# A change to a kernel

A Trainium2 kernel in raw Bass. Each change is traced through the code before it is run; then its result is given, and at the end why.

## The inputs

The reference program's inputs, by name, type and shape:

~~~text
x: float32 [32, 64, 512]
ctx_4096: float32 [32, 64, 512]
g_xattn: float32 [1]
g_ffn: float32 [1]
L0_xattn_Wq: float32 [4096, 512]
L0_xattn_Wk: float32 [1024, 512]
L0_xattn_Wv: float32 [1024, 512]
L0_xattn_Wd: float32 [512, 4096]
L0_ffn_qweight: int32 [512, 384]
L0_ffn_weight_scale: float32 [512, 1]
L0_ffn_weight_zero_point: float32 [512, 1]
L0_ffn_bias: float32 [512]
~~~

## The kernel

This version passes the check below. Parts that the changes do not touch are left out, as marked.

~~~python
from contextlib import ExitStack
import concourse.bass as bass
from concourse import mybir
F32 = mybir.dt.float32
F16 = mybir.dt.float16
BF16 = mybir.dt.bfloat16
I32 = mybir.dt.int32
ALU = mybir.AluOpType
ACT = mybir.ActivationFunctionType
AX = mybir.AxisListType
P = 128
B, S, D = 32, 64, 512
HEADS, GROUPS, DK = 32, 8, 128
HPG = HEADS // GROUPS
KC = D // P
TOKENS = B * S
BT = 512
# ... lines 18 to 24 stand in the diff
WARM_UP = (3, 3)
LN_EPS = 1e-5
XN_SCALE = 2.0 ** 8
W_BOUND = 2.0 ** 15
Q_SCALE = 2.0 ** -12
K_SCALE = 2.0 ** -15
P_SCALE = 2.0 ** 10
AV_SCALE = 2.0 ** -10
SCORE_UNSCALE = 1.0 / (XN_SCALE * W_BOUND * Q_SCALE * W_BOUND * W_BOUND * K_SCALE) * DK ** -0.5
Y_UNSCALE = 1.0 / (W_BOUND * W_BOUND * K_SCALE * W_BOUND)
MASKED = -3.0e38
RSQRT_MAGIC = 0x5F3759DF
BOUND_BITS = float(65 << 23)
FACTOR_BITS = float(204 << 23)
NORMS = ((1, 0), (1, 1), (2, 0), (1, 2), (2, 1), (1, 3), (2, 2), (2, 3))
# ... lines 40 to 42 left out
def build(nc, x, ctxT, wqT, wkT, wvT, wdT, g_x, g_f, qw, w_scale, w_zero, bias, out):
    with ExitStack() as stack:
        def sb(name, shape, dt=F32):
            return stack.enter_context(nc.sbuf_tensor(name, shape, dt))
        def bank(name):
            return stack.enter_context(nc.psum_tensor(name, [P, BT], F32))
        def sem(name):
            return stack.enter_context(nc.semaphore(name))
        kept_q = nc.dram_tensor("kept_q", [GROUPS, P, 2 * HPG * KC * DK], F16).ap()
        kept_k = nc.dram_tensor("kept_k", [GROUPS, P, 2 * KC * DK], F16).ap()
        kept_v = nc.dram_tensor("kept_v", [GROUPS, P, 2 * KC * DK], F16).ap()
        kept_d = nc.dram_tensor("kept_d", [GROUPS, P, 2 * HPG * D], F16).ap()
        xacc = sb("xacc", [P, 3, TILES, D])
        xT = sb("xT", [P, 2, 2, KC, BT], F16)
        cT = sb("cT", [P, 2, 2, KC, BT], F16)
        raw_q = sb("raw_q", [P, 2, HPG, KC, DK])
        raw_k = sb("raw_k", [P, 2, KC, DK])
        raw_v = sb("raw_v", [P, 2, KC, DK])
        raw_d = sb("raw_d", [P, 2, HPG, D])
        wq = sb("wq", [P, 2, 2, HPG, KC, DK], F16)
# ... lines 63 to 74 stand in the diff
        ff_raw = raw_q[:, 0, :, :, :].rearrange("p h k n -> p (h k n)")[:, 0:3 * D].bitcast(I32).rearrange(
            "p (c n) -> p c n", c=3)
        ff_int = raw_d[:, 0, :, :].bitcast(I32)
        xs = raw_q[:, 1, :, :, :].rearrange("p h k n -> p h (k n)")
        wd_last = raw_d[:, 1, :, :].rearrange("p h n -> p (h n)").bitcast(F16).rearrange(
            "p (c h n) -> p c h n", c=2, h=HPG)
        ff_w = sb("ff_w", [P, KC, D], F16)
        ff_rows = sb("ff_rows", [P, 3, D])
        ZERO_ROW, SCALE_ROW, BIAS_ROW = range(3)
        xn = sb("xn", [P, TILES, D])
        xh = sb("xh", [P, TILES, 2, D], F16)
        junk = sb("junk", [P, 2 * D], BF16)
        ident = sb("ident", [P, P], F16)
# ... lines 88 to 96 stand in the diff
        w_ss = sb("w_ss", [P, 6])
        w_exp = sb("w_exp", [P, 4], I32)
        w_pow = sb("w_pow", [P, GROUPS + 1, 4])
        w_mul = sb("w_mul", [P, GROUPS + 1, 4])
        w_prod = sb("w_prod", [P, 2, GROUPS])
        c_ss = sb("c_ss", [P, 2])
        c_exp = sb("c_exp", [P, 1], I32)
        c_pow = sb("c_pow", [P, BLOCKS])
        c_mul = sb("c_mul", [P, BLOCKS])
        c_both = sb("c_both", [P, 2, BLOCKS])
        f_score = sb("f_score", [P, STEPS])
        f_y = sb("f_y", [P, STEPS])
        bn = sb("bn", [P, TILES, 6])
        mv = sb("mv", [P, TILES, 2])
# ... lines 111 to 117 left out
        x_sum = sb("x_sum", [P, BLOCKS * TILES])
        pa = [bank("pa0"), bank("pa1")]
        py = [bank("py0"), bank("py1")]
        av = [bank("av0"), bank("av1")]
        ps = bank("ps")
        pp = bank("pp")
# ... lines 124 to 137 left out
        const_0 = sem("const_0")
        const_ok = sem("const_ok")
        tanh_ok = sem("tanh_ok")
        tgy_ok = sem("tgy_ok")
        w_ss_ok, w_nm, w_exp_ok, w_mul_ok, w_pow_ok = [
            sem(s) for s in ("w_ss_ok", "w_nm", "w_exp_ok", "w_mul_ok", "w_pow_ok")]
        c_ss_ok, c_nm, c_exp_ok, c_mul_ok, c_pow_ok, c_both_ok = [
            sem(s) for s in ("c_ss_ok", "c_nm", "c_exp_ok", "c_mul_ok", "c_pow_ok", "c_both_ok")]
# ... lines 146 to 157 left out
        q_mm, q_hi, q_lo = sem("q_mm"), sem("q_hi"), sem("q_lo")
        k_mm, k_hi, k_lo = sem("k_mm"), sem("k_hi"), sem("k_lo")
        v_mm, v_hi, v_lo = sem("v_mm"), sem("v_hi"), sem("v_lo")
        s_mm, s_masked = sem("s_mm"), sem("s_masked")
        max_ok, shifted, exp_ok = sem("max_ok"), sem("shifted"), sem("exp_ok")
        sum_ok, inv_ok, norm_ok = sem("sum_ok"), sem("inv_ok"), sem("norm_ok")
        p_hi, p_lo = sem("p_hi"), sem("p_lo")
        pT_mm, pT_ok = sem("pT_mm"), sem("pT_ok")
        av_mm, av_hi, av_lo = sem("av_mm"), sem("av_hi"), sem("av_lo")
        y_mm, y_ok = sem("y_mm"), sem("y_ok")
        ffw_int, ffw_ok = sem("ffw_int"), sem("ffw_ok")
        row_ok = sem("row_ok")
        f_mm, f_scaled = sem("f_mm"), sem("f_scaled")
        xb_ok, xr_ok = sem("xb_ok"), sem("xr_ok")
        out_pool, out_dve = sem("out_pool"), sem("out_dve")
        def wait(eng, s, count):
            if count > 0:
                eng.wait_ge(s, count)
        def loads(g):
# ... lines 177 to 182 stand in the diff
            if s == 1:
                return 3 if col == 0 else 4
            return s + 3
        def squares_done(s):
            return 4 + 6 * s if s < GROUPS else 4 + 6 * (GROUPS - 1) + 2
        def squares_before(s):
            return 0 if s == 0 else squares_done(s - 1) + (2 if s >= 3 else 0)
        def norm_step(tb):
            return 6 if tb == 0 else 4
        def norm_of(n):
            g, tb = n % GROUPS, n // GROUPS
            if g == norm_step(tb) and tb < BLOCKS - 1:
                return NORMS.index((1, tb + 1))
            if g == 0 and tb > 0:
# ... lines 197 to 205 left out
        LAST = STEPS - 1
        LATE = tuple(range((BLOCKS - 2) * TILES, (BLOCKS - 1) * TILES))
        def ffn_of(n):
            g, tb = n % GROUPS, n // GROUPS
            if g == 1 and 0 < tb < BLOCKS - 1:
# ... lines 211 to 216 left out
        def _(sp):
            def load_qkv(g):
# ... lines 219 to 222 left out
                sp.dma_start(raw_q[:, par, :, :, :],
                             wqT[g].rearrange("p (h k n) -> p h k n", h=HPG, k=KC)).then_inc(wq_ld[par], 16)
# ... lines 225 to 232 left out
            def load_d(g):
# ... lines 234 to 236 left out
                sp.dma_start(raw_d[:, g % 2, :, :],
                             wdT[g].rearrange("p (h n) -> p h n", h=HPG)).then_inc(wd_ld[g % 2], 16)
# ... lines 239 to 272 left out
            def duplicate_v(m):
                sp.wait_ge(v_hi, m + 1)
                sp.wait_ge(v_lo, m + 1)
                for half in range(2):
                    for src in range(2):
                        sp.dma_start(v_dup[half * S:(half + 1) * S, m % 2, src::2, :, :],
                                     v_nat[src * S:(src + 1) * S, :, :, :]).then_inc(v_dup_ld[m % 2], 16)
            def load_block(tb):
                wait(sp, stored, 16 * TILES * (tb - 2))
# ... lines 282 to 302 left out
            for half in range(2):
                sp.dma_start(raw_q[:, 0, 2 * half:2 * half + 2, :, :].rearrange("p h k n -> p (h k n)"),
                             wqT[0][:, half * 2 * D:(half + 1) * 2 * D]).then_inc(wq0_ld[half], 16)
# ... lines 306 to 316 left out
            for n in range(STEPS):
# ... lines 318 to 326 left out
                if g == 1 and tb + 1 < BLOCKS:
# ... lines 328 to 333 left out
                        load_d(g + 2)
                if GROUPS <= m + 1 < STEPS:
                    back_qkv(m + 1)
                if m < STEPS:
                    duplicate_v(m)
                if ffn_of(n) is not None:
                    for t in range(ffn_of(n) * TILES, (ffn_of(n) + 1) * TILES):
                        store(t)
            for t in LATE + FFN_DVE:
                store(t)
            sp.wait_ge(stored, 16 * BLOCKS * TILES)
        @block.gpsimd
        def _(pool):
# ... lines 347 to 360 stand in the diff
                    pool.tensor_tensor(cT[:, tb % 2, LO, kc, :], c_raw[:, kc, :], cT[:, tb % 2, HI, kc, :],
                                       ALU.subtract).then_inc(c_lo, 1)
            scaled = 0
            def weight_lo(out, raw, hi, scale, done):
                nonlocal scaled
                scaled += 1
                pool.tensor_scalar(raw, raw, scale, None, ALU.mult).then_inc(w_scaled, 1)
                pool.wait_ge(w_scaled, scaled)
                pool.tensor_tensor(out, raw, hi, ALU.subtract).then_inc(done, 1)
            def split_wd(g, h):
                pool.wait_ge(wd_hi, 4 * g + h + 1)
                weight_lo(wd[:, LO, h, :], raw_d[:, g % 2, h, :], wd[:, HI, h, :], w_mul[:, g + 1, 3:4], wd_lo)
            def split_wk(g):
                pool.wait_ge(wk_hi, g + 1)
                pool.wait_ge(wk_lo, g)
                weight_lo(wk[:, g % 2, LO, :, :], raw_k[:, g % 2, :, :], wk[:, g % 2, HI, :, :], w_mul[:, g, 1:2], wk_lo)
            def split_wv(g):
                pool.wait_ge(wv_hi, g + 1)
                pool.wait_ge(wv_lo, g)
                weight_lo(wv[:, g % 2, LO, :, :], raw_v[:, g % 2, :, :], wv[:, g % 2, HI, :, :], w_mul[:, g, 2:3], wv_lo)
            def ln_lo(t):
                pool.wait_ge(x_hi, t + 1)
                pool.tensor_tensor(xh[:, t % TILES, LO, :], xn[:, t % TILES, :], xh[:, t % TILES, HI, :],
                                   ALU.subtract).then_inc(x_lo, 1)
            def ln_rstd(call):
# ... lines 386 to 392 left out
                for i in range(3):
                    y = rs[:, i, :]
                    chained(pool.tensor_tensor(rs_t[:, :], y, y, ALU.mult))
                    chained(pool.tensor_tensor(rs_t[:, :], rs_t[:, :], half_var[:, :], ALU.mult))
                    chained(pool.tensor_scalar(rs_t[:, :], rs_t[:, :], 1.5, 1.0 if i < 2 else XN_SCALE,
                                               ALU.add, ALU.mult))
                    chained(pool.tensor_tensor(rs[:, i + 1, :] if i < 2 else rstd[:, :], rs_t[:, :], y, ALU.mult))
            def residual(t):
                if t == 0:
                    pool.wait_ge(row_ok, 3)
                pool.wait_ge(xn_ok, TILES * NORMS.index((2, t // TILES)) + t % TILES + 1)
                pool.tensor_tensor(acc(t), acc(t), ff_rows[:, BIAS_ROW, :], ALU.add).then_inc(xb_ok, 1)
            def ffn_add(t):
                pool.wait_ge(xr_ok, t + 1)
# ... lines 407 to 413 stand in the diff
            for n in range(STEPS):
                g, tb = n % GROUPS, n // GROUPS
                call = norm_of(n)
                if n == 0:
                    split_wk(1)
                    split_wv(1)
                if call is not None:
                    ln_rstd(call)
                if tb == 0:
                    for h in range(HPG):
                        split_wd(g, h)
                if call is not None:
                    for t in range(TILES):
# ... lines 427 to 433 left out
                if g in (5, 6) and tb + 1 < BLOCKS:
# ... lines 435 to 444 left out
        def _(act):
            def ctx_squares(tb, w_before):
                act.wait_ge(c_ld, 16 * (tb + 1))
                for half in range(2):
                    if half == 0:
# ... lines 450 to 452 left out
                    act.activation(junk[:, :], c_raw[:, 2 * half:2 * half + 2, :].rearrange("p k n -> p (k n)"),
                                   ACT.Square, accum_out=c_ss[:, half:half + 1]).then_inc(c_ss_ok, 1)
            def squares_q(s, half, c_before=0):
                if half == 0:
                    if s > 0:
                        act.wait_ge(wq_ld[s % 2], loads(s) - (16 if s % 2 == 0 else 0))
                    wait(act, c_ss_ok, c_before)
                if s == 0:
                    act.wait_ge(wq0_ld[half], 16)
                wait(act, w_ss_ok, squares_before(s) + half)
                act.activation(junk[:, :],
                               raw_q[:, s % 2, 2 * half:2 * half + 2, :, :].rearrange("p h k n -> p (h k n)"),
                               ACT.Square, accum_out=w_ss[:, 4 * half:4 * half + 1]).then_inc(w_ss_ok, 1)
            def squares_kv(s, c_before=0):
                act.wait_ge(wk_ld[s % 2], loads(s))
                act.wait_ge(wv_ld[s % 2], loads(s))
                wait(act, c_ss_ok, c_before)
# ... lines 470 to 473 left out
            def squares_d(s, half):
                if half == 0:
                    act.wait_ge(wd_ld[(s - 1) % 2], loads(s - 1))
                act.wait_ge(w_ss_ok, (squares_done(s) - 2 if s < 3 else squares_done(s - 1)) + half)
                act.activation(junk[:, :], raw_d[:, (s - 1) % 2, 2 * half:2 * half + 2, :].rearrange("p h n -> p (h n)"),
                               ACT.Square, accum_out=w_ss[:, 3 + 2 * half:4 + 2 * half]).then_inc(w_ss_ok, 1)
            def split_ctx(tb, chunks):
                if 0 in chunks:
                    act.wait_ge(c_mul_ok, tb + 1)
                for kc in chunks:
                    part = c_raw[:, kc, :]
                    act.activation(cT[:, tb % 2, HI, kc, :], part, ACT.Copy, scale=c_mul[:, tb:tb + 1]).then_inc(c_hi, 1)
                    if tb == 0 and kc in C0_DVE:
                        continue
                    act.activation(part, part, ACT.Copy, scale=c_mul[:, tb:tb + 1]).then_inc(c_scaled, 1)
            def split_wq(g, h):
                if h == 0 or (g == 1 and h == 2):
                    act.wait_ge(w_mul_ok, scale_count(g, 0))
                    wait(act, q_kept, 16 * (g - 1))
                    act.wait_ge(wq_hi, 4 * g + h)
                act.activation(wq[:, g % 2, HI, h, :, :], raw_q[:, g % 2, h, :, :], ACT.Copy,
                               scale=w_mul[:, g, 0:1]).then_inc(wq_hi, 1)
            def split_wk(g):
                act.wait_ge(w_mul_ok, scale_count(g, 1))
                wait(act, k_kept, 16 * (g - 1))
                act.wait_ge(wk_hi, g)
                act.activation(wk[:, g % 2, HI, :, :], raw_k[:, g % 2, :, :], ACT.Copy,
                               scale=w_mul[:, g, 1:2]).then_inc(wk_hi, 1)
            def split_wv(g):
                wait(act, v_kept, 16 * (g - 1))
                act.wait_ge(wv_hi, g)
                act.activation(wv[:, g % 2, HI, :, :], raw_v[:, g % 2, :, :], ACT.Copy,
                               scale=w_mul[:, g, 2:3]).then_inc(wv_hi, 1)
            def split_wd(g, h):
                if h == 0:
                    act.wait_ge(w_mul_ok, scale_count(g + 1, 3))
                    wait(act, y_mm, 4 * g)
                    wait(act, d_kept, 16 * g)
                act.activation(wd[:, HI, h, :], raw_d[:, g % 2, h, :], ACT.Copy,
# ... lines 513 to 519 stand in the diff
                act.activation(k[:, HI, :], pa[0][:, :], ACT.Copy, scale=K_SCALE).then_inc(k_hi, 1)
            def v_part(m):
                act.wait_ge(v_mm, m + 1)
                wait(act, v_dup_ld[1 - m % 2], 64 * ((m + 1) // 2))
                act.activation(v_nat[:, :, HI, :], pa[1][:, :].rearrange("p (t n) -> p t n", t=TILES), ACT.Copy,
                               scale=K_SCALE).then_inc(v_hi, 1)
            def ln_hi(t, summed):
                act.wait_ge(xn_ok, t + 1)
                wait(act, xT_mm, t - TILES + 1)
                at = NORMS[t // TILES][1] * TILES + t % TILES
                act.activation(xh[:, t % TILES, HI, :], xn[:, t % TILES, :], ACT.Copy,
                               accum_out=x_sum[:, at:at + 1] if summed else None).then_inc(x_hi, 1)
            def ln_out(t):
                act.wait_ge(xT_mm, t + 1)
                par = NORMS[t // TILES][1] % 2
                at = t % TILES * P
                act.copy(xT[:, par, :, :, at:at + P],
# ... lines 537 to 550 stand in the diff
                    at = (2 * j + bb) * S
                    last = act.activation(att[:, HI, :, at:at + S],
                                          av[j % 2][:, bb * 256:(bb + 1) * 256].rearrange("p (h s) -> p h s", h=HPG),
                                          ACT.Copy, scale=AV_SCALE)
                last.then_inc(av_hi, 1)
            act.wait_ge(const_0, 1)
            act.activation(primed[:, :], ones[:, :], ACT.Exp)
            squares_q(0, 0)
            squares_q(0, 1)
            for t in range(TILES):
                ln_hi(t, False)
            for t in range(TILES):
                ln_out(t)
            ctx_squares(0, 2)
# ... lines 565 to 580 left out
            for n in range(STEPS):
# ... lines 582 to 585 left out
                if n == 0:
                    for h in range(2, HPG):
# ... lines 588 to 626 left out
                if g in (5, 6) and tb + 1 < BLOCKS:
                    split_ctx(tb + 1, (0, 1) if g == 5 else (2, 3))
                av_part(n, 2)
                if prep:
                    for h in range(HPG):
# ... lines 632 to 639 left out
                if g == 2 and tb + 1 < BLOCKS:
# ... lines 641 to 653 left out
        def _(dve):
            def powers_of_two(norms, exps, pow2, factor, nm, exp_done, mul_done, pow_done, count):
# ... lines 656 to 659 left out
                dve.tensor_scalar(factor.bitcast(I32), exps, -1.0, FACTOR_BITS, ALU.mult, ALU.add).then_inc(mul_done, 1)
                dve.tensor_scalar(pow2.bitcast(I32), exps, BOUND_BITS, None, ALU.add).then_inc(pow_done, 1)
            def ctx_scale(tb):
                col = slice(tb, tb + 1)
                powers_of_two(pp[:, 4:5], c_exp[:, :], c_pow[:, col], c_mul[:, col],
                              c_nm, c_exp_ok, c_mul_ok, c_pow_ok, tb + 1)
# ... lines 666 to 670 left out
            def weight_scale(s, cols):
                powers_of_two(pp[:, cols], w_exp[:, cols], w_pow[:, s, cols], w_mul[:, s, cols],
                              w_nm, w_exp_ok, w_mul_ok, w_pow_ok, scale_count(s, cols.start))
            def step_factors(n):
                dve.wait_ge(w_pow_ok, scale_count(n + 1, 3))
                dve.wait_ge(c_both_ok, 2)
                dve.tensor_scalar(f_score[:, n:n + 1], w_pow[:, n, 0:1], w_pow[:, n, 1:2], c_both[:, 0, 0:1],
# ... lines 678 to 681 left out
            def block_factors(tb):
# ... lines 683 to 690 left out
                dve.tensor_scalar(f_score[:, at], w_prod[:, 0, :], c_both[:, 0, tb:tb + 1], None,
# ... lines 692 to 695 left out
            def lo_part(out, in0, scale, hi, done):
                dve.scalar_tensor_tensor(out=out, in0=in0, scalar=scale, in1=hi,
                                         op0=ALU.mult, op1=ALU.subtract).then_inc(done, 1)
            def high(out, raw, scale, done):
                dve.tensor_scalar(out, raw, scale, None, ALU.mult).then_inc(done, 1)
            def ctx_lo(tb, chunks):
                for kc in chunks:
                    dve.wait_ge(c_hi, KC * tb + kc + 1)
                    lo_part(cT[:, tb % 2, LO, kc, :], c_raw[:, kc, :], c_mul[:, tb:tb + 1],
                            cT[:, tb % 2, HI, kc, :], c0_lo)
            def split_wq(g, h):
                dve.wait_ge(wq_hi, 4 * g + h + 1)
                lo_part(wq[:, g % 2, LO, h, :, :], raw_q[:, g % 2, h, :, :], w_mul[:, g, 0:1],
                        wq[:, g % 2, HI, h, :, :], wq_lo)
            def split_kv(w, raw, col, hi, lo):
                dve.wait_ge(hi, 1)
# ... lines 712 to 719 stand in the diff
            def v_part(m):
                dve.wait_ge(v_hi, m + 1)
                lo_part(v_nat[:, :, LO, :], pa[1][:, :].rearrange("p (t n) -> p t n", t=TILES), K_SCALE,
# ... lines 723 to 749 stand in the diff
                for bb in range(2):
                    at = (2 * j + bb) * S
                    last = dve.scalar_tensor_tensor(
                        out=att[:, LO, :, at:at + S],
                        in0=av[j % 2][:, bb * 256:(bb + 1) * 256].rearrange("p (h s) -> p h s", h=HPG),
                        scalar=AV_SCALE, in1=att[:, HI, :, at:at + S], op0=ALU.mult, op1=ALU.subtract)
                last.then_inc(av_lo, 1)
            def y_part(n, j):
                dve.wait_ge(y_mm, 4 * n + j + 1)
                t = (n // GROUPS) * TILES + j
                dve.scalar_tensor_tensor(out=acc(t), in0=py[j % 2][:, :], scalar=f_y[:, n:n + 1],
                                         in1=acc(t), op0=ALU.mult, op1=ALU.add).then_inc(y_ok, 1)
            def ln_bn(call, t):
# ... lines 763 to 770 left out
            def ln_stats(call):
# ... lines 772 to 775 left out
                dve.tensor_scalar(var_e[:, :], mv[:, :, 1], LN_EPS, None, ALU.add).then_inc(seed_ok, 1)
                dve.tensor_scalar(half_var[:, :], mv[:, :, 1], LN_EPS, -0.5, ALU.add, ALU.mult).then_inc(seed_ok, 1)
# ... lines 778 to 781 left out
                dve.tensor_scalar(rs[:, 0, :].bitcast(I32), rs_bits[:, :], -1.0, float(RSQRT_MAGIC),
                                  ALU.mult, ALU.add).then_inc(seed_ok, 1)
            def ln_stats_of(call, pair):
# ... lines 785 to 790 left out
                dve.tensor_scalar(var_e[:, two], mv[:, two, 1], LN_EPS, None, ALU.add).then_inc(seed_ok, 1)
                dve.tensor_scalar(half_var[:, two], mv[:, two, 1], LN_EPS, -0.5, ALU.add, ALU.mult).then_inc(seed_ok, 1)
# ... lines 793 to 796 left out
                dve.tensor_scalar(rs[:, 0, two].bitcast(I32), rs_bits[:, two], -1.0, float(RSQRT_MAGIC),
                                  ALU.mult, ALU.add).then_inc(seed_ok, 1)
                dve.wait_ge(seed_ok, before + 4)
            def rstd_here(before, at):
# ... lines 801 to 806 left out
                for i in range(3):
# ... lines 808 to 810 left out
                    if i < 2:
                        chained(dve.scalar_tensor_tensor(out=rs[:, i + 1, at], in0=rs_u[:, at], scalar=1.5, in1=y,
                                                         op0=ALU.add, op1=ALU.mult))
                chained(dve.tensor_scalar(rs_u[:, at], rs_u[:, at], 1.5, XN_SCALE, ALU.add, ALU.mult))
# ... lines 815 to 826 left out
            def ln_lo(t):
                dve.wait_ge(x_hi, t + 1)
                dve.wait_ge(xn_ok, t + 1)
                dve.tensor_tensor(xh[:, t % TILES, LO, :], xn[:, t % TILES, :], xh[:, t % TILES, HI, :],
# ... lines 831 to 850 left out
            def ffn_zero(t):
                dve.wait_ge(xb_ok, t + 1)
                dve.wait_ge(x_hi, TILES * NORMS.index((2, t // TILES)) + t % TILES + 1)
                dve.scalar_tensor_tensor(out=acc(t), in0=ff_rows[:, ZERO_ROW, :], scalar=x_sum[:, t:t + 1],
                                         in1=acc(t), op0=ALU.mult, op1=ALU.add).then_inc(xr_ok, 1)
            def ffn_scaled(t):
                wait_x_lo(dve, TILES * NORMS.index((2, t // TILES)) + t % TILES)
                dve.wait_ge(f_mm, t + 1)
                bank, part = (pa, xs) if t in LATE else (py, xn)
                dve.tensor_tensor(part[:, t % TILES, :], bank[t % 2][:, :], ff_rows[:, SCALE_ROW, :],
                                  ALU.mult).then_inc(f_scaled, 1)
            def ffn_result(t):
                dve.wait_ge(xr_ok, t + 1)
                dve.wait_ge(f_scaled, t + 1)
                dve.tensor_tensor(acc(t), acc(t), xn[:, t % TILES, :], ALU.add).then_inc(out_dve, 1)
# ... lines 866 to 874 left out
            high(wq[:, 0, HI, 0, :, :], raw_q[:, 0, 0, :, :], w_mul[:, 0, 0:1], wq_hi)
# ... lines 876 to 878 left out
            for h in range(1, HPG):
                high(wq[:, 0, HI, h, :, :], raw_q[:, 0, h, :, :], w_mul[:, 0, 0:1], wq_hi)
# ... lines 881 to 885 left out
            high(wk[:, 0, HI, :, :], raw_k[:, 0, :, :], w_mul[:, 0, 1:2], wk_hi)
            split_kv(wk, raw_k, 1, wk_hi, wk_lo)
            q_part(0, 1)
            high(wv[:, 0, HI, :, :], raw_v[:, 0, :, :], w_mul[:, 0, 2:3], wv_hi)
            split_kv(wv, raw_v, 2, wv_hi, wv_lo)
            q_part(0, 2)
            ctx_lo(0, C0_DVE)
            q_part(0, 3)
            dve.wait_ge(tanh_ok, 1)
            dve.tensor_scalar(tgy[:, :], tg[:, 0:1], Y_UNSCALE, None, ALU.mult).then_inc(tgy_ok, 1)
            dve.wait_ge(tgy_ok, 1)
            ctx_factors(0)
            k_part(0)
            weight_scale(1, slice(0, 1))
            dve.wait_ge(w_mul_ok, 3)
            for h in range(2):
                high(wq[:, 1, HI, h, :, :], raw_q[:, 1, h, :, :], w_mul[:, 1, 0:1], wq_hi)
# ... lines 903 to 909 stand in the diff
                ffn = ffn_of(n)
                prep = tb == 0 and g + 2 < GROUPS
                t0 = ffn * TILES if ffn is not None else 0
                if tb == 0:
                    step_factors(n)
                elif g == 0:
                    block_factors(tb)
                scores(n, 0)
                if n == 0:
                    for h in range(2, HPG):
                        split_wq(1, h)
                q_part(m, 0)
                scores(n, 1)
# ... lines 923 to 944 left out
                if g == 3 and tb + 1 < BLOCKS:
                    ctx_scale(tb + 1)
                    ctx_factors(tb + 1)
                for j in range(TILES):
# ... lines 949 to 961 left out
                    if g == norm_step(tb) - 2 and tb + 1 < BLOCKS and j in (1, 2):
                        ln_bn(NORMS.index((1, tb + 1)), j - 1)
                    if g == norm_step(tb) - 1 and tb + 1 < BLOCKS:
# ... lines 965 to 972 left out
            n, last = LAST, len(NORMS) - 1
# ... lines 974 to 990 left out
            ln_bn(last, 0)
            av_part(n, 2)
            y_part(n, 1)
            ln_bn(last, 1)
            av_part(n, 3)
            ln_stats_of(last, 0)
            rstd_here(10, slice(0, 2))
            ln_norm(TILES * last)
            ln_norm(TILES * last + 1)
            y_part(n, 2)
            ln_bn(last, 2)
            ln_lo(TILES * last)
            ln_lo(TILES * last + 1)
            y_part(n, 3)
            ln_bn(last, 3)
            ln_stats_of(last, 2)
            rstd_here(20, slice(2, 4))
            ln_norm(TILES * last + 2)
            ln_norm(TILES * last + 3)
            ln_lo(TILES * last + 2)
            ln_lo(TILES * last + 3)
# ... lines 1012 to 1022 left out
        def _(pe):
            def product(out, stationary, moving, count, ready=None):
                for i in range(count):
                    if ready:
                        ready(i)
                    for a, b in PASSES:
                        last = pe.matmul(out, stationary(a, i), moving(b, i),
                                         start=(i == 0 and (a, b) == PASSES[0]),
                                         stop=(i == count - 1 and (a, b) == PASSES[-1]))
                return last
            def q_unit(m, h):
# ... lines 1034 to 1039 left out
                if h == 0:
                    if g == 0:
                        pe.wait_ge(xT_ok, TILES * (NORMS.index((1, tb)) + 1))
                    wait(pe, k_hi, m)
                    wait(pe, k_lo, m)
                elif h == 1:
                    wait(pe, v_hi, m)
                    wait(pe, v_lo, m)
                else:
                    pe.wait_ge(q_hi, 4 * m + h - 1)
                    pe.wait_ge(q_lo, 4 * m + h - 1)
                product(pa[h % 2][:, :], lambda a, i: wq[:, m % 2, a, h, i, :], lambda b, i: xT[:, tb % 2, b, i, :],
                        KC).then_inc(q_mm, 1)
            def k_unit(m):
# ... lines 1054 to 1059 left out
                pe.wait_ge(q_hi, 4 * m + 3)
                pe.wait_ge(q_lo, 4 * m + 3)
# ... lines 1062 to 1068 left out
                product(pa[0][:, :], lambda a, i: wk[:, m % 2, a, i, :], lambda b, i: cT[:, tb % 2, b, i, :],
                        KC, chunk).then_inc(k_mm, 1)
            def v_unit(m, tiles):
                g, tb = m % GROUPS, m // GROUPS
                if 0 in tiles:
                    if tb == 0:
                        pe.wait_ge(wv_hi, g + 1)
                        pe.wait_ge(wv_lo, g + 1)
                    else:
                        pe.wait_ge(v_back[m % 2], backs(m))
                    pe.wait_ge(q_hi, 4 * m + 4)
                    pe.wait_ge(q_lo, 4 * m + 4)
                for t in tiles:
                    at = slice(t * P, (t + 1) * P)
                    last = product(pa[1][:, at], lambda a, i: cT[:, tb % 2, a, i, at],
                                   lambda b, i: wv[:, m % 2, b, i, :], KC)
# ... lines 1085 to 1101 stand in the diff
                pe.wait_ge(p_hi, 2 * n + p + 1)
                pe.wait_ge(p_lo, 2 * n + p + 1)
                wait(pe, pT_ok, 2 * n + p)
                if p == 0 and n < GROUPS:
                    pe.wait_ge(w_exp_ok, scale_count(n + 1, 3))
                if p == 0 and n % GROUPS == 4 and n // GROUPS + 1 < BLOCKS:
                    pe.wait_ge(c_exp_ok, n // GROUPS + 2)
                bank16 = pp[:, :].bitcast(F16)
                for b in range(BPB):
                    last = pe.transpose(bank16[:, b * P:(b + 1) * P],
                                        pr[:, p, b, :, :].rearrange("p c s -> p (c s)"), ident[:, :])
                last.then_inc(pT_mm, 1)
            def av_unit(n, j):
                if j == 0:
                    pe.wait_ge(pT_ok, 2 * n + 2)
                    pe.wait_ge(v_dup_ld[n % 2], 64 * (n // 2 + 1))
                wait(pe, av_hi, 4 * n + j - 1)
                wait(pe, av_lo, 4 * n + j - 1)
                if j < 2 and n > 0 and norm_of(n - 1) is not None:
                    pe.wait_ge(xT_ok, TILES * (norm_of(n - 1) + 1))
                for bb in range(2):
                    b = 2 * j + bb
                    for c in (HI, LO):
                        last = pe.matmul(av[j % 2][:, bb * 256:(bb + 1) * 256], v_dup[:, n % 2, b, c, :],
                                         pT[:, b, :, :].rearrange("p h s -> p (h s)"),
                                         start=(c == HI), stop=(c == LO))
                last.then_inc(av_mm, 1)
            def y_unit(n, j):
# ... lines 1130 to 1141 left out
                wait(pe, y_ok, 4 * n + j - 1)
                product(py[j % 2][:, :], lambda a, h: att[:, a, h, j * P:(j + 1) * P],
                        lambda b, h: (wd_last if n == LAST else wd)[:, b, h, :], HPG).then_inc(y_mm, 1)
            def ln_transpose(t, av_before):
                pe.wait_ge(x_hi, t + 1)
                wait_x_lo(pe, t)
                wait(pe, xT_ok, t - 1)
                wait(pe, av_hi, av_before)
                wait(pe, av_lo, av_before)
                bank16 = av[t % 2][:, :].bitcast(F16)
                for c in (HI, LO):
                    for i in range(KC):
# ... lines 1154 to 1158 left out
                        last = pe.transpose(bank16[:, at:at + P], part, ident[:, :])
                last.then_inc(xT_mm, 1)
            def ffn_unit(t, n):
# ... lines 1162 to 1175 left out
                if t not in FFN_DVE[:2]:
                    wait(pe, f_scaled, t - 1)
                par = (t // TILES) % 2
                bank = pa if t in LATE else py
                for i in range(KC):
                    for a in (HI, LO):
                        last = pe.matmul(bank[t % 2][:, :], xT[:, par, a, i, t % TILES * P:(t % TILES + 1) * P],
                                         ff_w[:, i, :], start=(i == 0 and a == HI), stop=(i == KC - 1 and a == LO))
                last.then_inc(f_mm, 1)
            def norm_sum(col, parts):
                for i, part in enumerate(parts):
                    last = pe.matmul(pp[:, col:col + 1], ones[:, :].to_broadcast([P, P]), part,
                                     start=(i == 0), stop=(i == len(parts) - 1))
                return last
            def ctx_norm(tb, w_before):
                pe.wait_ge(c_ss_ok, 2 * tb + 2)
                pe.wait_ge(w_exp_ok, w_before)
                norm_sum(4, [c_ss[:, i:i + 1] for i in range(2)]).then_inc(c_nm, 1)
            def weight_norms(first, last, ready, c_before=0):
                pe.wait_ge(w_ss_ok, ready)
                wait(pe, c_exp_ok, c_before)
                halves = [c for c in (0, 3) if first <= c <= last]
                done = pe.matmul(pp[:, first:last + 1], ones[:, :].to_broadcast([P, P]), w_ss[:, first:last + 1],
                                 start=True, stop=not halves)
                if halves:
                    at = slice(halves[0], halves[-1] + 1, 3)
                    more = slice(4 + halves[0] // 3, 5 + halves[-1] // 3)
                    done = pe.matmul(pp[:, at], ones[:, :].to_broadcast([P, P]), w_ss[:, more],
                                     start=False, stop=True)
                done.then_inc(w_nm, 1)
            def warm_up(count):
                for _ in range(count):
                    pe.matmul(pp[:, :], ident[:, :], ident[:, :].unsqueeze(1).to_broadcast([P, BT // P, P]),
                              start=True, stop=True)
            pe.wait_ge(const_ok, 1)
# ... lines 1211 to 1213 left out
            pe.wait_ge(w_exp_ok, 1)
# ... lines 1215 to 1220 left out
            weight_norms(1, 2, 4, 1)
            q_unit(0, 2)
            q_unit(0, 3)
            k_unit(0)
            v_unit(0, range(TILES // 2))
            pe.wait_ge(w_exp_ok, 2)
            weight_norms(0, 0, 6)
            v_unit(0, range(TILES // 2, TILES))
            pe.wait_ge(w_exp_ok, 3)
            weight_norms(1, 3, squares_done(1))
            for n in range(LAST):
                g, tb, m = n % GROUPS, n // GROUPS, n + 1
                call = norm_of(n)
                ffn = ffn_of(n)
                t0 = ffn * TILES if ffn is not None else 0
                score_unit(n, 0)
                q_unit(m, 0)
                score_unit(n, 1)
                q_unit(m, 1)
                if ffn is not None:
                    ffn_unit(t0, n)
                q_unit(m, 2)
                if ffn is not None:
                    ffn_unit(t0 + 1, n)
                q_unit(m, 3)
                if ffn is not None:
                    ffn_unit(t0 + 2, n)
                p_transpose(n, 0)
                if ffn is not None:
                    ffn_unit(t0 + 3, n)
                k_unit(m)
                p_transpose(n, 1)
                v_unit(m, range(TILES // 2))
                av_unit(n, 0)
                av_unit(n, 1)
# ... lines 1256 to 1258 left out
                if g == 3 and tb + 1 < BLOCKS:
                    ctx_norm(tb + 1, scale_count(g + 2, 0) if tb == 0 else scale_count(GROUPS, 3))
                if n == LAST - 1:
                    av_unit(n, 2)
                    av_unit(n, 3)
                    continue
                y_unit(n, 0)
                av_unit(n, 2)
                y_unit(n, 1)
                av_unit(n, 3)
                y_unit(n, 2)
                if call is not None:
                    ln_transpose(TILES * call, 4 * n + 4)
                    ln_transpose(TILES * call + 1, 4 * n + 4)
                y_unit(n, 3)
                if call is not None:
                    ln_transpose(TILES * call + 2, 4 * n + 4)
                    ln_transpose(TILES * call + 3, 4 * n + 4)
            n, t0 = LAST, TILES * (len(NORMS) - 1)
            score_unit(n, 0)
            y_unit(n - 1, 0)
            score_unit(n, 1)
            y_unit(n - 1, 1)
            y_unit(n - 1, 2)
            p_transpose(n, 0)
            y_unit(n - 1, 3)
            p_transpose(n, 1)
            ffn_unit(LATE[0], n)
            av_unit(n, 0)
            av_unit(n, 1)
            ffn_unit(LATE[1], n)
            y_unit(n, 0)
            av_unit(n, 2)
            y_unit(n, 1)
            av_unit(n, 3)
            y_unit(n, 2)
            y_unit(n, 3)
            ffn_unit(LATE[2], n)
# ... lines 1297 to 1302 left out
def kernel(**inputs):
# ... lines 1304 to 1307 left out
    laid = {
        "x": a["x"].reshape(BLOCKS * TILES, P, D),
        "ctxT": a["ctx_4096"].reshape(BLOCKS, BT, KC, P).transpose(0, 3, 2, 1).reshape(BLOCKS, P, KC * BT),
        "wqT": a["L0_xattn_Wq"].reshape(GROUPS, HPG, DK, KC, P).transpose(0, 4, 1, 3, 2).reshape(GROUPS, P, HPG * KC * DK),
        "wkT": a["L0_xattn_Wk"].reshape(GROUPS, DK, KC, P).transpose(0, 3, 2, 1).reshape(GROUPS, P, KC * DK),
        "wvT": a["L0_xattn_Wv"].reshape(GROUPS, DK, KC, P).transpose(0, 3, 2, 1).reshape(GROUPS, P, KC * DK),
        "wdT": a["L0_xattn_Wd"].reshape(D, GROUPS, HPG, DK).transpose(1, 3, 2, 0).reshape(GROUPS, DK, HPG * D),
# ... lines 1315 to 1325 left out
    result = nc.dram_tensor("out_x", (BLOCKS * TILES, P, D), F32, kind="ExternalOutput").ap()
    build(nc, *args, result)
    r = run_bass_kernel_spmd(nc, [{f"in_{name}": v for name, v in laid.items()}], core_ids=[0])
    return r.results[0]["out_x"].reshape(B, S, D)
~~~

## The check

Each version is built for the chip and then run in the instruction-level simulator with its race detector on. The run must end, and the outputs must be finite and agree with the reference within bounds. A version can fail by a data race, a semaphore race, a deadlock, NaN or inf, wrong values, a read of memory that it has not written, or a refusal by the build. The simulator fills memory that was never written with NaN and refuses most reads of bytes that still belong to an earlier tile.

## Change 1, to the kernel above

~~~diff
--- before.py
+++ after.py
@@ -18,7 +18,8 @@
 BLOCKS = TOKENS // BT
 TILES = BT // P
 BPB = BT // S
-PAIRS = HPG // 2
+HALVES = 2
+HQ = S // HALVES
 STEPS = BLOCKS * GROUPS
 HI, LO = 0, 1
 PASSES = ((HI, HI), (HI, LO), (LO, HI))
@@ -63,12 +64,12 @@
         wk = sb("wk", [P, 2, 2, KC, DK], F16)
         wv = sb("wv", [P, 2, 2, KC, DK], F16)
         wd = sb("wd", [P, 2, HPG, D], F16)
-        q = sb("q", [P, 2, BPB, HPG, S], F16)
+        q = sb("q", [P, 2, BPB, HALVES, HPG, HQ], F16)
         k = sb("k", [P, 2, BT], F16)
         v_nat = sb("v_nat", [P, TILES, 2, DK], F16)
         v_dup = sb("v_dup", [P, 2, BPB, 2, DK], F16)
-        sc = sb("sc", [P, PAIRS, BPB, S])
-        pr = sb("pr", [P, PAIRS, BPB, 2, S], F16)
+        sc = sb("sc", [P, HALVES, BPB, S])
+        pr = sb("pr", [P, HALVES, BPB, 2, S], F16)
         pT = sb("pT", [P, BPB, HPG, S], F16)
         att = sb("att", [P, 2, HPG, BT], F16)
         c_raw = sb("c_raw", [P, KC, BT])
@@ -88,9 +89,9 @@
         mask = sb("mask", [P, 1, S])
         ones = sb("ones", [P, 1])
         primed = sb("primed", [P, 1])
-        row_max = sb("row_max", [P, PAIRS, BPB])
-        row_sum = sb("row_sum", [P, PAIRS, BPB])
-        row_inv = sb("row_inv", [P, PAIRS, BPB])
+        row_max = sb("row_max", [P, HALVES, BPB])
+        row_sum = sb("row_sum", [P, HALVES, BPB])
+        row_inv = sb("row_inv", [P, HALVES, BPB])
         gates = sb("gates", [P, 2])
         tg = sb("tg", [P, 2])
         tgy = sb("tgy", [P, 1])
@@ -177,6 +178,8 @@
             return 16 * (g // 2 + 1)
         def backs(m):
             return 16 * ((m - GROUPS) // 2 + 1)
+        def keys(u):
+            return HQ * (u + 1)
         def scale_count(s, col):
             if s == 0:
                 return 1 if col == 0 else 2
@@ -347,14 +350,15 @@
             pool.memset(ones[:, :], 1.0).then_inc(const_0, 1)
             pool.memset(ident[:, :], 0.0).then_inc(const_0, 1)
             pool.memset(mask[:, :, :], 0.0).then_inc(const_0, 1)
-            pool.wait_ge(const_0, 3)
+            pool.memset(pr[:, 0, :, :, HQ:S], 0.0).then_inc(const_0, 1)
+            pool.wait_ge(const_0, 4)
             pool.affine_select(out=ident[:, :], in_=ident[:, :], compare_op=ALU.not_equal, fill=1.0, base=0,
                                pattern=[[-1, P]], channel_multiplier=1).then_inc(const_ok, 1)
-            for half in range(2):
-                pool.wait_ge(const_ok, half + 1)
-                rows = mask[half * S:(half + 1) * S, 0, :]
+            for h in range(HPG):
+                pool.wait_ge(const_ok, h + 1)
+                rows = mask[h * HQ:(h + 1) * HQ, 0, HQ:S]
                 pool.affine_select(out=rows, in_=rows, compare_op=ALU.is_ge, fill=MASKED, base=0,
-                                   pattern=[[-1, S]], channel_multiplier=1).then_inc(const_ok, 1)
+                                   pattern=[[-1, HQ]], channel_multiplier=1).then_inc(const_ok, 1)
             def ctx_lo(tb, chunks):
                 for kc in chunks:
                     pool.wait_ge(c_scaled, c_count(tb, kc))
@@ -407,7 +411,7 @@
                 pool.wait_ge(f_scaled, t + 1)
                 part = xs[:, t % TILES, :] if t in LATE else xn[:, t % TILES, :]
                 pool.tensor_tensor(acc(t), acc(t), part, ALU.add).then_inc(out_pool, 1)
-            pool.wait_ge(const_ok, 3)
+            pool.wait_ge(const_ok, 1 + HPG)
             ln_lo(0)
             ln_lo(2)
             ctx_lo(0, range(KC - len(C0_DVE)))
@@ -513,7 +517,8 @@
                                scale=w_mul[:, g + 1, 3:4]).then_inc(wd_hi, 1)
             def q_part(m, h):
                 act.wait_ge(q_mm, 4 * m + h + 1)
-                act.activation(q[:, HI, :, h, :], pa[h % 2][:, :].rearrange("p (b s) -> p b s", b=BPB), ACT.Copy,
+                act.activation(q[:, HI, :, :, h, :],
+                               pa[h % 2][:, :].rearrange("p (b u s) -> p b u s", b=BPB, u=HALVES), ACT.Copy,
                                scale=Q_SCALE).then_inc(q_hi, 1)
             def k_part(m):
                 act.wait_ge(k_mm, m + 1)
@@ -537,14 +542,14 @@
                          av[t % 2][:, :].bitcast(F16).rearrange("p (c k n) -> p c k n", c=2, k=KC)).then_inc(xT_ok, 1)
             def exp(n, p):
                 act.wait_ge(shifted, 2 * n + p + 1)
-                act.activation(sc[:, p, :, :], sc[:, p, :, :], ACT.Exp).then_inc(exp_ok, 1)
+                act.activation(sc[:, p, :, 0:keys(p)], sc[:, p, :, 0:keys(p)], ACT.Exp).then_inc(exp_ok, 1)
             def p_part(n, p):
                 act.wait_ge(norm_ok, 2 * n + p + 1)
-                act.copy(pr[:, p, :, HI, :], sc[:, p, :, :]).then_inc(p_hi, 1)
+                act.copy(pr[:, p, :, HI, 0:keys(p)], sc[:, p, :, 0:keys(p)]).then_inc(p_hi, 1)
             def p_transposed(n, p):
                 act.wait_ge(pT_mm, 2 * n + p + 1)
-                act.copy(pT[:, :, 2 * p:2 * p + 2, :],
-                         pp[:, :].bitcast(F16).rearrange("p (b e s) -> p b e s", b=BPB, e=2)).then_inc(pT_ok, 1)
+                act.copy(pT[:, :, :, p * HQ:(p + 1) * HQ],
+                         pp[:, :].bitcast(F16).rearrange("p (b h s) -> p b h s", b=BPB, h=HPG)).then_inc(pT_ok, 1)
             def av_part(n, j):
                 act.wait_ge(av_mm, 4 * n + j + 1)
                 for bb in range(2):
@@ -712,8 +717,8 @@
                 lo_part(w[:, 0, LO, :, :], raw[:, 0, :, :], w_mul[:, 0, col:col + 1], w[:, 0, HI, :, :], lo)
             def q_part(m, h):
                 dve.wait_ge(q_hi, 4 * m + h + 1)
-                lo_part(q[:, LO, :, h, :], pa[h % 2][:, :].rearrange("p (b s) -> p b s", b=BPB), Q_SCALE,
-                        q[:, HI, :, h, :], q_lo)
+                lo_part(q[:, LO, :, :, h, :], pa[h % 2][:, :].rearrange("p (b u s) -> p b u s", b=BPB, u=HALVES), Q_SCALE,
+                        q[:, HI, :, :, h, :], q_lo)
             def k_part(m):
                 dve.wait_ge(k_hi, m + 1)
                 lo_part(k[:, LO, :], pa[0][:, :], K_SCALE, k[:, HI, :], k_lo)
@@ -723,27 +728,27 @@
                         v_nat[:, :, HI, :], v_lo)
             def scores(n, p):
                 dve.wait_ge(s_mm, 2 * n + p + 1)
-                dve.scalar_tensor_tensor(out=sc[:, p, :, :], in0=ps[:, :].rearrange("p (b s) -> p b s", b=BPB),
-                                         scalar=f_score[:, n:n + 1], in1=mask[:, :, :].to_broadcast([P, BPB, S]),
+                dve.scalar_tensor_tensor(out=sc[:, p, :, 0:keys(p)], in0=ps[:, 0:BPB * keys(p)].rearrange("p (b s) -> p b s", b=BPB),
+                                         scalar=f_score[:, n:n + 1], in1=mask[:, :, S - keys(p):S].to_broadcast([P, BPB, keys(p)]),
                                          op0=ALU.mult, op1=ALU.add).then_inc(s_masked, 1)
                 dve.wait_ge(s_masked, 2 * n + p + 1)
-                dve.tensor_reduce(row_max[:, p, :], sc[:, p, :, :], AX.X, ALU.max).then_inc(max_ok, 1)
+                dve.tensor_reduce(row_max[:, p, :], sc[:, p, :, 0:keys(p)], AX.X, ALU.max).then_inc(max_ok, 1)
                 dve.wait_ge(max_ok, 2 * n + p + 1)
-                dve.tensor_tensor(sc[:, p, :, :], sc[:, p, :, :],
-                                  row_max[:, p, :].unsqueeze(2).to_broadcast([P, BPB, S]),
+                dve.tensor_tensor(sc[:, p, :, 0:keys(p)], sc[:, p, :, 0:keys(p)],
+                                  row_max[:, p, :].unsqueeze(2).to_broadcast([P, BPB, keys(p)]),
                                   ALU.subtract).then_inc(shifted, 1)
             def normalise(n, p):
                 dve.wait_ge(exp_ok, 2 * n + p + 1)
-                dve.tensor_reduce(row_sum[:, p, :], sc[:, p, :, :], AX.X, ALU.add).then_inc(sum_ok, 1)
+                dve.tensor_reduce(row_sum[:, p, :], sc[:, p, :, 0:keys(p)], AX.X, ALU.add).then_inc(sum_ok, 1)
                 dve.wait_ge(sum_ok, 2 * n + p + 1)
                 dve.reciprocal(row_inv[:, p, :], row_sum[:, p, :]).then_inc(inv_ok, 1)
                 dve.wait_ge(inv_ok, 2 * n + p + 1)
-                dve.scalar_tensor_tensor(out=sc[:, p, :, :], in0=sc[:, p, :, :], scalar=P_SCALE,
-                                         in1=row_inv[:, p, :].unsqueeze(2).to_broadcast([P, BPB, S]),
+                dve.scalar_tensor_tensor(out=sc[:, p, :, 0:keys(p)], in0=sc[:, p, :, 0:keys(p)], scalar=P_SCALE,
+                                         in1=row_inv[:, p, :].unsqueeze(2).to_broadcast([P, BPB, keys(p)]),
                                          op0=ALU.mult, op1=ALU.mult).then_inc(norm_ok, 1)
             def p_part(n, p):
                 dve.wait_ge(p_hi, 2 * n + p + 1)
-                dve.tensor_tensor(pr[:, p, :, LO, :], sc[:, p, :, :], pr[:, p, :, HI, :],
+                dve.tensor_tensor(pr[:, p, :, LO, 0:keys(p)], sc[:, p, :, 0:keys(p)], pr[:, p, :, HI, 0:keys(p)],
                                   ALU.subtract).then_inc(p_lo, 1)
             def av_part(n, j):
                 dve.wait_ge(av_hi, 4 * n + j + 1)
@@ -903,7 +908,7 @@
                 split_wq(1, h)
             v_part(0)
             weight_scale(1, slice(1, 4))
-            dve.wait_ge(const_ok, 3)
+            dve.wait_ge(const_ok, 1 + HPG)
             for n in range(LAST):
                 g, tb, m = n % GROUPS, n // GROUPS, n + 1
                 call = norm_of(n)
@@ -1085,17 +1090,17 @@
                 if TILES - 1 in tiles:
                     last.then_inc(v_mm, 1)
             def score_unit(n, p):
-                pe.wait_ge(q_hi, 4 * n + 2 * p + 2)
-                pe.wait_ge(q_lo, 4 * n + 2 * p + 2)
                 if p == 0:
+                    pe.wait_ge(q_hi, 4 * n + 4)
+                    pe.wait_ge(q_lo, 4 * n + 4)
                     pe.wait_ge(k_hi, n + 1)
                     pe.wait_ge(k_lo, n + 1)
                 wait(pe, s_masked, 2 * n + p)
                 for b in range(BPB):
                     for a, c in PASSES:
-                        last = pe.matmul(ps[:, b * S:(b + 1) * S],
-                                         q[:, a, b, 2 * p:2 * p + 2, :].rearrange("p e s -> p (e s)"),
-                                         k[:, c, b * S:(b + 1) * S],
+                        last = pe.matmul(ps[:, b * keys(p):(b + 1) * keys(p)],
+                                         q[:, a, b, p, :, :].rearrange("p h s -> p (h s)"),
+                                         k[:, c, b * S:b * S + keys(p)],
                                          start=((a, c) == PASSES[0]), stop=((a, c) == PASSES[-1]))
                 last.then_inc(s_mm, 1)
             def p_transpose(n, p):
~~~

### Trace

**Step 1. Hunks in order.**
- Constants: `PAIRS` goes; `HALVES = 2` and `HQ = 32` arrive.
- Buffers: `q` becomes `[P, 2, BPB, HALVES, HPG, HQ]`. `sc`, `pr`, `row_max`, `row_sum` and `row_inv` take `HALVES` in place of `PAIRS`.
- `keys(u)` gives 32 for u=0 and 64 for u=1.
- Pool setup: a memset of `pr[:, 0, :, :, HQ:S]`, a `const_0` count of 4, and four mask selects counted in `const_ok`.
- The two `const_ok` waits (Pool, DVE) go from 3 to `1 + HPG`.
- ACT: `q_part`, `exp`, `p_part` and `p_transposed` get new views of `q`, `sc`, `pr`, `pT`, `pp`.
- DVE: `q_part`, `scores`, `normalise` and `p_part` get the same views and `keys(p)` widths.
- PE: `score_unit` waits for all four heads at p=0, reads `q[:, a, b, p, :, :]`, and writes `ps` in columns of `keys(p)`.

**Step 2. Sizes.** With BT=512 and S=64, BPB is 8. A `q` part per partition was 8·4·64 = 2048 elements and is now 8·2·4·32 = 2048. `PAIRS` was 2 and `HALVES` is 2, so the other tiles keep their sizes. No space question arises.

**Step 3. Constants and mask.** Are `const_ok` values consistent? The ident select gives 1. The loop h=0..3 waits for 1, 2, 3, 4 and leaves 5, which equals `1 + HPG`. Each select covers partitions 32h to 32h+31 and columns 32 to 63, keeping 0 where row−column ≥ 0 and putting `MASKED` elsewhere. For p=0, `mask[:, :, S - keys(p):S]` is columns 32:64, the triangle. For p=1 it is columns 0:64, 32 zeros and then the triangle. Score row h·32+s is query 32p+s, so both masks are causal. This closes.

**Step 4. `pr` zero columns.** Who writes `pr[:, 0, :, :, 32:64]` before the transpose? `pool.memset(pr[:, 0, :, :, HQ:S], 0.0)` does, for HI and LO. `pool.wait_ge(const_0, 4)` comes before the `const_ok` increments, and `dve.wait_ge(const_ok, 1 + HPG)` comes before the step loop. PE reads `pr` only after `p_lo`, which DVE increments inside the loop. The chain covers the memset, and later steps rewrite only 0:32.

**Step 5. Shapes after the softmax.** `pr[:, p, b, :, :]` gives 128 columns (c, s), so the transpose has (c, key) in its partitions and (h, query) in its 128 columns. The bank view `(b h s)` with b=8, h=4 gives s=32, matching the `pT[:, :, :, p * HQ:(p + 1) * HQ]` target. `v_dup` holds tokens twice along partitions, matching c by s. Then `av_unit` reads `(h s)` with 256 columns, as before. In `ps`, p=0 uses 8·32 = 256 columns and p=1 uses 512, and DVE reads exactly `0:BPB * keys(p)`. Each b is its own group, finished before the next begins, so a `start` that clears the bank's bits spoils no open sum.

**Step 6. Waits moved to p=0 in `score_unit`.** Can `q_hi >= 4n+4` at p=0 block for ever? `v_unit(n, ...)` with 0 in its tiles already waits for `q_hi, 4 * m + 4` with m equal to that step, earlier on PE. The count has therefore been reached, and no cycle is added. The p=1 wait lost nothing, because PE passes p=0 first.

**Step 7. Reuse of `q`.** `q` has no parity dimension: step m = n+1 overwrites what step n reads. Which order protects the reads? PE in the loop issues `score_unit(n, 0)`, `q_unit(m, 0)`, `score_unit(n, 1)`, `q_unit(m, 1)`.

In the old layout `score_unit(n, 0)` read heads 0 and 1 and `score_unit(n, 1)` read heads 2 and 3. `q_part(m, 0)` wrote only head 0, whose reader had gone before `q_unit(m, 0)` on PE.

In the new layout `score_unit(n, 1)` reads `q[:, a, b, 1, :, :]`, which holds all four heads, head 0 included. `q_part(m, 0)` writes `q[:, HI, :, :, 0, :]`, which is both halves of head 0 for every b. The two overlap in `q[:, HI, b, 1, 0, :]`, and likewise in LO.

**Step 8. Does any wait order them?** Take n=0, m=1.
- ACT `q_part(1, 0)` waits for `q_mm >= 5`, which `q_unit(1, 0)` increments. That unit is issued before `score_unit(0, 1)`, so the count says nothing of the later matmuls.
- DVE `q_part(1, 0)` waits for `q_hi >= 5` only and writes LO. On DVE it stands after `scores(0, 0)` (`s_mm >= 1`) and before `scores(0, 1)`, the first wait there for `s_mm >= 2`.
- PE `score_unit(0, 1)` waits for `s_masked >= 1`, from `scores(0, 0)`, and nothing holds it back from, or after, the `q` writes.

The `s_mm` value that would show the read finished is 2, and DVE waits for it after its write. The same holds in a middle trip, n=10 and m=11: `q_mm >= 45` precedes `s_mm >= 22`. It holds in the last loop trip, n=LAST−1, too.

**Step 9. Could ACT's unseen lines supply the order?** Lines 582 to 626 are left out. An ACT wait for `shifted >= 2n+2` ahead of `q_part(m, 0)` would need DVE `scores(n, 1)`, which stands behind DVE `q_part(m, 0)`, which waits for that very `q_hi`. That would be a cycle, and it already would have been one in the passing code. A direct ACT wait on `s_mm` or on a later PE count is not printed, and the old layout had no need of one. The printed waits leave the pair unordered. The Trainium skill's overview states that engines run in parallel and synchronise only through semaphores, so PE's position in its own queue protects nothing here.

**Step 10. The other heads.** `q_part(m, 1)` follows `q_unit(m, 1)`, issued after `score_unit(n, 1)`. The TensorE page says matmuls start and complete in program order, so `q_mm >= 4m+2` implies those reads are done. Heads 2 and 3 follow likewise. Only head 0 is exposed.

**Step 11. `pT` and `sc` reuse.** `p_transposed(n+1, 0)` needs `pT_mm >= 2n+3`, from a transpose issued after `av_unit(n, 3)`, so the old `pT` readers are done. `scores(n+1, p)` rewrites `sc` behind its wait on `s_mm`, which `score_unit(n+1, p)` raises after PE's `p_transpose(n, p)` has waited for `p_lo`, so DVE's own read in `p_part(n, p)` is covered; that part's `p_hi` wait covers ACT's read. These close.

**Step 12. Weighing.** The mask, zero fill, shapes and counts hold up. The fault is the write of head 0 by `q_part(m, 0)` against the read by `score_unit(n, 1)`, present from n=0 in every trip and independent of schedule as a missing order. Wrong scores could follow if the write lands first, but the race detector should meet the unordered pair first. The forecast is a data race on `q`.

Verdict before the run: it fails with a data race (chance of passing: 4 in 100).

### Result

The version failed with a data race.

~~~text
RaceCondition: Single-core race (core 0)
WRITE(q) without proper synchronization with prior op READ(q) which is PE instruction #193, but this WRITE is only synchronized with PE instructions through #191.
Prior Instruction I-5869 :  PE Matmult out=[dt.float32@ps_set:[[512, 128], [1, 64]]] in=[dt.float16@k_set+512:[[1024, 128], [1, 64]], dt.float16@q_set+128:[[4096, 128], [1, 128]]] start_tensor_calc=False stop_tensor_calc=False tile_size=(128, 128) tile_position=(0, 0) 
Current Instruction I-1378 : ACT Activation wait:S[q_mm]>=5 out=[dt.float16@q_set:[[4096, 128], [128, 16], [1, 32]]] in=[dt.float32@pa0_set:[[512, 128], [1, 512]], 0, 0.000244140625, 0] func=ActivationFunctionType.Copy  update:S[q_hi]++1
~~~

## Trying a fix

Steps 7 and 8 found it. ACT I-1378, waiting for `q_mm` >= 5, is `q_part(1, 0)`. PE #193, reading `q_set+128` and `k_set+512`, is the HI/LO pass of `score_unit(0, 1)` for b=0; the wait reaches #191, the end of `q_unit(1, 0)`.

~~~diff
--- before.py
+++ after.py
@@ -518,4 +518,6 @@
             def q_part(m, h):
                 act.wait_ge(q_mm, 4 * m + h + 1)
+                if h == 0:
+                    wait(act, s_mm, 2 * m)
                 act.activation(q[:, HI, :, :, h, :],
                                pa[h % 2][:, :].rearrange("p (b u s) -> p b u s", b=BPB, u=HALVES), ACT.Copy,
~~~

For head 0 of step m, ACT now waits for `s_mm` of 2m, reached when `score_unit(m - 1, 1)` ends; m=0 needs no wait. DVE's LO write inherits the order through `q_hi`. PE needs only `s_masked` of 2m-1, from `scores(m - 1, 0)`, which stands before DVE's `q_part(m, 0)`, so the printed order has no cycle. The risks are a left-out ACT line that DVE needs first, and a value or race fault hidden so far. Chance of passing: 88 in 100.

The patched version passed the check.

The pass confirms that ACT's wait on `s_mm` orders the head-0 write after `score_unit(m - 1, 1)`, and that the left-out lines, named as a risk in the forecast, close no cycle; the patched version was not run on a chip. The patch cures the fault and keeps the whole change. It gives up the overlap of ACT's head-0 copy with those scores. Issuing `score_unit(n, 1)` before `q_unit(m, 0)` on PE is another place.

## Why change 1 failed

The deciding rule is in the Trainium skill's overview: engines synchronise only through semaphores, so a count on `q_mm` covers PE only up to the unit that raised it. Before the change, `2 * p:2 * p + 2` left head 0 to `score_unit(n, 0)`, issued ahead of `q_unit(m, 0)`, so that count covered its last reader. A chip is exposed too: step n's scores could use step n+1's head 0.

The trace in hindsight. Steps 7 and 8 hold and decided it. The recount agrees: for n=10, 4·11+1 = 45 and 2·10+2 = 22.

Step 9 rested on left-out ACT lines. The message settles that doubt, since it shows how far the write was synchronised with PE. Step 10's claim that only head 0 is exposed fits the message, which names just the HI write of head 0; the LO write by DVE was not reported. In the patched version DVE gets its order through `q_hi`, and no wait was added for heads 1 to 3.

The patched version's pass agrees with steps 3 to 5 on mask, zero fill and views, in the simulator only. No second fault was named.

To carry over. When a tile that is written again is regrouped so that a later matmul reads a slice that an earlier one used to finish with, recheck the semaphores that free the slice. The writer's waits must lead back, directly or through other engines' waits, to a count raised by the new last reader, by a matmul issued after it, or by a drain behind it.
